# A change to a kernel

A Trainium2 kernel in Tile for eight cores. Each change is traced through the code before it is run; then its result is given, and at the end why.

## The inputs

From the reference program:

~~~python
kernel_name = 'mk_recurrent_d2_jaxref_r8_e3ce61'
~~~

The reference program's inputs, by name, type and shape, before any split over the cores:

~~~text
L0_attn_x: bfloat16 [16, 256, 128]
L0_attn_phazor: bfloat16 [128, 2]
L0_attn_phazor_init: bfloat16 [128, 2]
L0_attn_last_conv_re: bfloat16 [128]
L0_attn_last_conv_im: bfloat16 [128]
L0_ffn_router_w: bfloat16 [128, 32]
L0_ffn_w_gate: bfloat16 [32, 128, 96]
L0_ffn_w_up: bfloat16 [32, 128, 96]
L0_ffn_w_down: bfloat16 [32, 96, 128]
L0_ffn_sh_gate: bfloat16 [128, 256]
L0_ffn_sh_up: bfloat16 [128, 256]
L0_ffn_sh_down: bfloat16 [256, 128]
L0_ffn_sh_gate_w: bfloat16 [128, 1]
L1_attn_wq: bfloat16 [128, 128]
L1_attn_bq: bfloat16 [128]
L1_attn_wk: bfloat16 [128, 128]
L1_attn_bk: bfloat16 [128]
L1_attn_wv: bfloat16 [128, 128]
L1_attn_bv: bfloat16 [128]
L1_ffn_w_gate: bfloat16 [8, 128]
L1_ffn_w_fc: bfloat16 [8, 64, 128]
L1_ffn_w_proj: bfloat16 [8, 128, 64]
~~~

## The kernel

This version passes the check below.

~~~python
import concourse.bass as bass
import concourse.tile as tile
from concourse import mybir
from concourse.replica_groups import get_cc_xor_peer_info
F32 = mybir.dt.float32
F16 = mybir.dt.float16
BF16 = mybir.dt.bfloat16
ALU = mybir.AluOpType
ACT = mybir.ActivationFunctionType
AX = mybir.AxisListType
EPS = 1e-5
def input_shard_spec():
    return {"L0_attn_x": (("core_a", "core_b", "hbm"), None, None)}
def bc(ap, shape):
    return ap.broadcast_to(shape)
def kernel(tc, ins, outs):
    nc = tc.nc
    out = outs[0][:, :, :]
    ins = {k: v[tuple(slice(None) for _ in v.shape)] for k, v in ins.items()}
    V, S, G, T, Y = nc.vector, nc.scalar, nc.gpsimd, nc.tensor, nc.sync
    mul, add, sub = ALU.mult, ALU.add, ALU.subtract
    with (
        tc.sbuf_pool(name="w", bufs=1) as wp,
        tc.sbuf_pool(name="work", bufs=1) as sp,
        tc.sbuf_pool(name="loop", bufs=8) as lp,
        tc.psum_pool(name="pg", bufs=2) as pg,
        tc.psum_pool(name="pu", bufs=3) as pu,
        tc.psum_pool(name="po", bufs=1) as po,
        tc.psum_pool(name="pm", bufs=2) as pm,
        tc.manual_schedule(),
    ):
        def ps(shape, dt=F32):
            return pm.tile(shape, dt, tag="m", name="m")
        def gtile(shape=(128, 512), dt=F32):
            return pg.tile(list(shape), dt, tag="g", name="g")
        def utile(shape=(128, 512), dt=F32):
            return pu.tile(list(shape), dt, tag="u", name="u")
        x = sp.tile([128, 4, 128], BF16, name="x")
        rw = wp.tile([128, 33], BF16, name="rw")
        pz = wp.tile([128, 6], BF16, name="pz")
        Y.dma_start(out=x[:].rearrange("p (b s) d -> p b (s d)", b=2),
                    in_=ins["L0_attn_x"].rearrange("b (p s) d -> p b (s d)", s=2))
        S.dma_start(out=rw[:, 0:32], in_=ins["L0_ffn_router_w"][:, :])
        Y.dma_start(out=pz[:, 0:2], in_=ins["L0_attn_phazor"][:, :])
        S.dma_start(out=rw[:, 32:33], in_=ins["L0_ffn_sh_gate_w"][:, :])
        S.preload_act_table_set("natural_log_exp_and_others")
        idf = wp.tile([128, 128], F32, name="idf")
        G.memset(idf[:], 0.0)
        G.affine_select(out=idf[:], in_=idf[:], compare_op=ALU.not_equal, fill=1.0, base=0,
                        pattern=[[-1, 128]], channel_multiplier=1)
        G.dma_start(out=pz[:, 2:4], in_=ins["L0_attn_phazor_init"][:, :])
        wg = wp.tile([128, 32, 96], BF16, name="wg")
        wu = wp.tile([128, 32, 96], BF16, name="wu")
        wd = wp.tile([128, 4, 768], BF16, name="wd")
        wdv = ins["L0_ffn_w_down"].flatten_outer_dims()
        wgv = ins["L0_ffn_w_gate"].rearrange("e h i -> h e i")
        wuv = ins["L0_ffn_w_up"].rearrange("e h i -> h e i")
        def load_group(q, n=1):
            es = slice(8 * q, 8 * q + 8)
            Y.dma_start(out=wg[:, es, :], in_=wgv[:, es, :])
            Y.dma_start(out=wu[:, es, :], in_=wuv[:, es, :])
            if n:
                Y.dma_start(out=wd[:, q:q + n, :], in_=wdv[768 * q:768 * (q + n), :].rearrange("(q p c) h -> p q (c h)", c=6, q=n))
        load_group(0)
        load_group(1)
        Y.dma_start(out=pz[:, 4:5], in_=ins["L0_attn_last_conv_re"][:].unsqueeze(1))
        Y.dma_start(out=pz[:, 5:6], in_=ins["L0_attn_last_conv_im"][:].unsqueeze(1))
        shg = wp.tile([128, 256], BF16, name="shg")
        shu = wp.tile([128, 256], BF16, name="shu")
        shd = wp.tile([128, 2, 128], BF16, name="shd")
        wqkv = wp.tile([128, 3, 128], BF16, name="wqkv")
        bq = wp.tile([128, 1], BF16, name="bq")
        bv = wp.tile([128, 128], BF16, name="bv")
        nidb = wp.tile([128, 128], BF16, name="nidb")
        G.memset(nidb[:], 0.0)
        G.affine_select(out=nidb[:], in_=nidb[:], compare_op=ALU.not_equal, fill=-1.0, base=0,
                        pattern=[[-1, 128]], channel_multiplier=1)
        fcn = wp.tile([128, 4, 128], BF16, name="fcn")
        pjn = wp.tile([128, 8, 64], BF16, name="pjn")
        rg1 = wp.tile([8, 128], BF16, name="rg1")
        def load_rest():
            load_group(2, 2)
            load_group(3, 0)
            Y.dma_start(out=shg[:], in_=ins["L0_ffn_sh_gate"][:, :])
            Y.dma_start(out=shu[:], in_=ins["L0_ffn_sh_up"][:, :])
            Y.dma_start(out=shd[:], in_=ins["L0_ffn_sh_down"].rearrange("(c p) h -> p c h", p=128))
            Y.dma_start(out=wqkv[:, 0, :], in_=ins["L1_attn_wq"][:, :])
            Y.dma_start(out=wqkv[:, 1, :], in_=ins["L1_attn_wk"][:, :])
            Y.dma_start(out=wqkv[:, 2, :], in_=ins["L1_attn_wv"][:, :])
            Y.dma_start(out=bq[:], in_=ins["L1_attn_bq"][:].unsqueeze(1))
            Y.dma_start(out=bv[:], in_=bc(ins["L1_attn_bv"][:].unsqueeze(0), [128, 128]))
            Y.dma_start(out=fcn[:], in_=ins["L1_ffn_w_fc"].flatten_outer_dims().rearrange("(p c) h -> p c h", c=4))
            Y.dma_start(out=pjn[:], in_=ins["L1_ffn_w_proj"].rearrange("e h i -> h e i"))
            Y.dma_start(out=rg1[:], in_=ins["L1_ffn_w_gate"][:, :])
        onesb = wp.tile([128, 128], BF16, name="onesb")
        V.memset(onesb[:], 1.0)
        warm = wp.tile([128, 512], BF16, name="warm")
        V.memset(warm[:], 0.0)
        negc = wp.tile([128, 128], BF16, name="negc")
        V.memset(negc[:], -1.0 / 128.0)
        epst = wp.tile([128, 1], F32, name="epst")
        V.memset(epst[:], EPS)
        half = wp.tile([128, 1], F32, name="half")
        V.memset(half[:], -0.5)
        euler = wp.tile([128, 1], F32, name="euler")
        V.memset(euler[:], 2.718281828459045)
        idb = wp.tile([128, 128], BF16, name="idb")
        V.tensor_copy(out=idb[:], in_=idf[:])
        idh = wp.tile([128, 128], F16, name="idh")
        V.tensor_copy(out=idh[:], in_=idf[:])
        sel = wp.tile([128, 5, 128], F16, name="sel")
        V.tensor_copy(out=sel[:, 0:4, :].rearrange("k q (e r) -> k (q e) r", r=16),
                      in_=bc(idh[:, 0:32].unsqueeze(2), [128, 32, 16]))
        V.tensor_copy(out=sel[:, 4, :], in_=bc(idh[:, 32:33], [128, 128]))
        def warm_up(n, p_w):
            for _ in range(n):
                T.matmul(p_w, lhsT=onesb[:], rhs=warm[:], start=True, stop=True, skip_group_check=True)
        p_warm = utile()
        phf = sp.tile([128, 6], F32, name="phf")
        G.tensor_copy(out=phf[:, 0:2], in_=pz[:, 0:2])
        sc = sp.tile([128, 8], F32, name="sc")
        G.tensor_tensor(out=sc[:, 0:2], in0=phf[:, 0:2], in1=phf[:, 0:2], op=mul)
        G.tensor_tensor(out=sc[:, 2:3], in0=sc[:, 0:1], in1=sc[:, 1:2], op=add)
        X = sp.tile([128, 2, 2, 256], F32, name="X")
        TT = sp.tile([128, 2, 2, 2, 128], F32, name="TT")
        G.tensor_copy(out=phf[:, 2:4], in_=pz[:, 2:4])
        def unit_phazor():
            G.tensor_tensor(out=sc[:, 4:5], in0=sc[:, 3:4], in1=sc[:, 3:4], op=mul)
            G.tensor_tensor(out=sc[:, 4:5], in0=sc[:, 4:5], in1=sc[:, 2:3], op=mul)
            G.tensor_scalar(out=sc[:, 4:5], in0=sc[:, 4:5], scalar1=-0.5, scalar2=1.5, op0=mul, op1=add)
            G.tensor_tensor(out=sc[:, 5:6], in0=sc[:, 4:5], in1=sc[:, 3:4], op=mul)
            G.tensor_tensor(out=X[:, :, 0, 0], in0=phf[:, 0:2], in1=bc(sc[:, 5:6], [128, 2]), op=mul)
            G.tensor_tensor(out=TT[:, :, :, 0, 0], in0=bc(X[:, :, 0, 0].unsqueeze(1), [128, 2, 2]),
                            in1=bc(phf[:, 2:4].unsqueeze(2), [128, 2, 2]), op=mul)
            G.tensor_tensor(out=X[:, 0, 1, 0:1], in0=TT[:, 0, 0, 0, 0:1], in1=TT[:, 1, 1, 0, 0:1], op=add)
            G.tensor_tensor(out=X[:, 1, 1, 0:1], in0=TT[:, 0, 1, 0, 0:1], in1=TT[:, 1, 0, 0, 0:1], op=sub)
        dec = sp.tile([128, 1], F32, name="dec")
        def conv_scalars():
            G.tensor_copy(out=phf[:, 4:6], in_=pz[:, 4:6])
            G.tensor_scalar(out=phf[:, 5:6], in0=phf[:, 5:6], scalar1=-1.0, scalar2=0.0, op0=mul, op1=add)
        def level(k):
            n = 1 << k
            G.tensor_tensor(out=TT[:, :, :, :, 0:n].rearrange("p w a b t -> p w (a b) t"),
                            in0=bc(X[:, :, :, 0:n].rearrange("p a b t -> p (a b) t").unsqueeze(1), [128, 2, 4, n]),
                            in1=bc(X[:, :, 0, n - 1:n].unsqueeze(3), [128, 2, 4, n]), op=mul)
            G.tensor_tensor(out=X[:, 0, :, n:2 * n], in0=TT[:, 0, 0, :, 0:n], in1=TT[:, 1, 1, :, 0:n], op=sub)
            G.tensor_tensor(out=X[:, 1, :, n:2 * n], in0=TT[:, 0, 1, :, 0:n], in1=TT[:, 1, 0, :, 0:n], op=add)
        warm_up(4, p_warm[:])
        p_xt = ps([128, 4, 128], BF16)
        for j in range(4):
            T.transpose(p_xt[:, j, :], x[:, j, :], idb[:])
        xT = sp.tile([128, 512], BF16, name="xT")
        S.copy(out=xT[:], in_=p_xt[:].rearrange("p j t -> p (j t)"))
        st0 = sp.tile([128, 4, 6], F32, name="st0")
        mv0 = sp.tile([128, 4, 2], F32, name="mv0")
        rs0 = sp.tile([128, 4], F32, name="rs0")
        xn = sp.tile([128, 4, 128], F16, name="xn")
        mx0 = sp.tile([128, 4, 8], F32, name="mx0")
        ex = sp.tile([128, 4, 32], F32, name="ex")
        mk = sp.tile([128, 4, 32], F32, name="mk")
        cw = sp.tile([128, 4, 33], F16, name="cw")
        z0 = sp.tile([128, 4], F32, name="z0")
        zs = sp.tile([128, 4], F32, name="zs")
        cwT = sp.tile([128, 512], F16, name="cwT")
        V.memset(cwT[:], 0.0)
        cwb = sp.tile([128, 5, 512], F16, name="cwb")
        xnT = sp.tile([128, 512], F16, name="xnT")
        for j in range(3):
            V.bn_stats(out=st0[:, j, :], in_=x[:, j, :])
        p_cs = ps([128, 32])
        T.matmul(p_cs[:], lhsT=negc[:], rhs=rw[:, 0:32], start=True, stop=True)
        rwh = wp.tile([128, 2, 32], BF16, name="rwh")
        V.tensor_copy(out=rwh[:, 0, :], in_=p_cs[:])
        V.bn_stats(out=st0[:, 3, :], in_=x[:, 3, :])
        V.tensor_tensor(out=rwh[:, 1, :], in0=p_cs[:], in1=rwh[:, 0, :], op=sub)
        for j in range(4):
            V.bn_aggr(out=mv0[:, j, :], in_=st0[:, j, :])
        S.activation(out=rs0[:], in_=mv0[:, :, 1], func=ACT.Ln, bias=epst[:])
        S.activation(out=sc[:, 6:7], in_=sc[:, 2:3], func=ACT.Ln)
        S.activation(out=rs0[:], in_=rs0[:], func=ACT.Exp, scale=-0.5)
        S.activation(out=sc[:, 3:4], in_=sc[:, 6:7], func=ACT.Exp, scale=-0.5)
        S.activation(out=sc[:, 7:8], in_=sc[:, 6:7], func=ACT.Exp, scale=0.5)
        S.activation(out=dec[:], in_=sc[:, 7:8], func=ACT.Exp, scale=-1.0)
        warm_up(1, p_warm[:])
        p_lg = ps([128, 4, 32])
        for j in range(4):
            for k in range(3):
                T.matmul(p_lg[:, j, :], lhsT=xT[:, 128 * j:128 * j + 128], rhs=rw[:, 0:32] if k == 2 else rwh[:, k, :],
                         start=(j == 0 and k == 0), stop=(k == 2), skip_group_check=True)
        for j in range(4):
            V.max(out=mx0[:, j, :], in_=p_lg[:, j, :])
        V.tensor_tensor(out=ex[:], in0=p_lg[:], in1=bc(mx0[:, :, 0:1], [128, 4, 32]), op=sub)
        V.tensor_tensor(out=ex[:], in0=ex[:], in1=bc(rs0[:].unsqueeze(2), [128, 4, 32]), op=mul)
        S.activation(out=ex[:], in_=ex[:], func=ACT.Exp)
        S.preload_act_table_set("silu_and_others")
        for j in range(3):
            V.tensor_scalar(out=xn[:, j, :], in0=x[:, j, :], scalar1=mv0[:, j, 0:1], scalar2=rs0[:, j:j + 1],
                            op0=sub, op1=mul)
        G.tensor_scalar(out=xn[:, 3, :], in0=x[:, 3, :], scalar1=mv0[:, 3, 0:1], scalar2=rs0[:, 3:4], op0=sub, op1=mul)
        unit_phazor()
        warm_up(3, p_warm[:])
        p_xn = [utile([128, 2, 128], F16), gtile([128, 2, 128], F16)]
        for j in range(4):
            T.transpose(p_xn[j // 2][:, j % 2, :], xn[:, j, :], idh[:])
        V.tensor_copy(out=xnT[:, 0:256], in_=p_xn[0][:].rearrange("p j t -> p (j t)"))
        V.tensor_copy(out=xnT[:, 256:512], in_=p_xn[1][:].rearrange("p j t -> p (j t)"))
        p_gt = None
        def shared_gate():
            nonlocal p_gt
            p_gt = ps([128, 4])
            for j in range(4):
                T.matmul(p_gt[:, j:j + 1], lhsT=xnT[:, 128 * j:128 * j + 128], rhs=rw[:, 32:33],
                         start=(j == 0), stop=True, skip_group_check=True)
        def shared_gate2():
            S.activation(out=z0[:], in_=p_gt[:], func=ACT.Tanh, scale=0.5)
            V.tensor_scalar(out=cw[:, :, 32], in0=z0[:], scalar1=0.5, scalar2=0.5, op0=mul, op1=add)
        def routing2():
            V.tensor_tensor(out=mk[:], in0=p_lg[:], in1=bc(mx0[:, :, 3:4], [128, 4, 32]), op=ALU.is_ge)
            V.tensor_tensor(out=ex[:], in0=ex[:], in1=mk[:], op=mul)
            V.tensor_reduce(out=zs[:], in_=ex[:], axis=AX.X, op=add)
            V.reciprocal(out=zs[:], in_=zs[:])
            V.tensor_tensor(out=cw[:, :, 0:32], in0=ex[:], in1=bc(zs[:].unsqueeze(2), [128, 4, 32]), op=mul)
        def routing3():
            p_cw = ps([33, 4, 128], F16)
            for j in range(4):
                T.transpose(p_cw[:, j, :], cw[:, j, :], idh[:])
            V.tensor_copy(out=cwT[0:33, :], in_=p_cw[:].rearrange("p j t -> p (j t)"))
        def spread(q):
            p_b = ps([128, 512])
            T.matmul(p_b[:], lhsT=sel[:, q, :], rhs=cwT[:], start=True, stop=True)
            S.copy(out=cwb[:, q, :], in_=p_b[:])
        ax = sp.tile([128, 2, 2, 256], F32, name="ax")
        gs = sp.tile([128, 2, 2, 256], F32, name="gs")
        sT = sp.tile([128, 512], F32, name="sT")
        def conv_ax():
            xv = xnT[:].rearrange("d (b s p) -> d b p s", b=2, s=2)
            for c in range(2):
                G.tensor_tensor(out=ax[:, c].rearrange("d b (p s) -> d b p s", s=2), in0=xv,
                                in1=bc(X[:, c, 1:2, :].rearrange("d o (p s) -> d o p s", s=2), [128, 2, 128, 2]), op=mul)
        def conv_scan(c, b):
            V.tensor_tensor_scan(out=gs[:, c, b, :], data0=bc(dec[:], [128, 256]), data1=ax[:, c, b, :],
                                 initial=phf[:, 4 + c:5 + c], op0=mul, op1=add)
        def conv_post():
            for c in range(2):
                G.tensor_tensor(out=ax[:, c], in0=gs[:, c], in1=bc(X[:, c, 0:1, :], [128, 2, 256]), op=mul)
        def conv_sum():
            G.tensor_tensor(out=sT[:].rearrange("d (b s p) -> d b p s", b=2, s=2),
                            in0=ax[:, 0].rearrange("d b (p s) -> d b p s", s=2),
                            in1=ax[:, 1].rearrange("d b (p s) -> d b p s", s=2), op=add)
        AW = wp.tile([128, 256], F16, name="AW")
        A, wvT = AW[:, 0:128], AW[:, 128:256]
        cr = wp.tile([128, 9], F32, name="cr")
        cbd = wp.tile([128, 128], F16, name="cbd")
        onesh = wp.tile([128, 256], F16, name="onesh")
        cb, rgT = cr[:, 0:1], cr[:, 1:9]
        fcT = wp.tile([128, 512], BF16, name="fcT")
        pjT = wp.tile([128, 4, 128], BF16, name="pjT")
        v = wp.tile([128, 4, 129], F16, name="v")
        V.memset(v[:, :, 128:129], 4.0)
        rgc = wp.tile([8, 128], F32, name="rgc")
        rgm = wp.tile([8, 1], F32, name="rgm")
        def prep_r():
            V.tensor_reduce(out=rgm[:], in_=rg1[:], axis=AX.X, op=add)
            V.tensor_scalar(out=rgm[:], in0=rgm[:], scalar1=-1.0 / 128.0, scalar2=None, op0=mul)
            V.tensor_scalar(out=rgc[:], in0=rg1[:], scalar1=rgm[:], scalar2=None, op0=add)
        def prep_a():
            p_a = gtile([128, 265])
            T.matmul(p_a[:, 256:257], lhsT=wqkv[:, 1, :], rhs=bq[:], start=True, stop=True, skip_group_check=True)
            T.matmul(p_a[:, 257:265], lhsT=rgc[:], rhs=idf[0:8, 0:8], start=False, stop=True, skip_group_check=True)
            T.matmul(p_a[:, 0:128], lhsT=wqkv[:, 0, :], rhs=wqkv[:, 1, :], start=False, stop=True, skip_group_check=True)
            T.matmul(p_a[:, 128:256], lhsT=wqkv[:, 2, :], rhs=idb[:], start=False, stop=True, skip_group_check=True)
            S.copy(out=cr[:], in_=p_a[:, 256:265])
            S.copy(out=AW[:], in_=p_a[:, 0:256])
        def prep_f():
            p_f = gtile([128, 4, 128], BF16)
            for c in range(4):
                T.transpose(p_f[:, c, :], fcn[:, c, :], idb[:])
            S.copy(out=fcT[:], in_=p_f[:].rearrange("p c h -> p (c h)"))
        def prep_p():
            p_p = gtile([128, 4, 128], BF16)
            for c in range(4):
                T.transpose(p_p[:, c, :], pjn[:].rearrange("p e i -> p (e i)")[:, c:c + 509:4], idb[:])
            return p_p
        NCH = 26
        COPY_U = {1, 3, 7, 11, 13, 14, 15, 16, 17, 19, 21, 22, 24, 25}
        POOL_B = {12, 18}
        p_o = po.tile([128, 4, 128], F32, name="p_o")
        acts, mids = {}, {}
        def wslice(w, sh, c):
            if c >= 24:
                return sh[:, 128 * (c - 24):128 * (c - 23)]
            f0 = 768 * (c // 6) + c % 6
            return w[:].rearrange("h e i -> h (e i)")[:, f0:f0 + 763:6]
        gus, pair_md, last = {}, {}, []
        def up_mm(c):
            p_g, p_u = gtile(), utile()
            T.matmul(p_g[:], lhsT=wslice(wg, shg, c), rhs=xnT[:], start=True, stop=True)
            T.matmul(p_u[:], lhsT=wslice(wu, shu, c), rhs=xnT[:], start=True, stop=True)
            gus[c] = p_g, p_u
        def up_ew(c):
            p_g, p_u = gus[c]
            if c % 2 == 0:
                pair_md[c] = lp.tile([128, 2, 512], F16, tag="md2", name="md2", bufs=5)
            md = pair_md[c - c % 2][:, c % 2, :]
            if c in COPY_U:
                si = lp.tile([128, 512], F16, tag="sh", name="sh", bufs=3)
                uu = lp.tile([128, 512], F16, tag="uu", name="uu", bufs=3)
                if c >= 24:
                    S.copy(out=uu[:], in_=p_u[:])
                S.activation(out=si[:], in_=p_g[:], func=ACT.Silu)
                if c < 24:
                    S.copy(out=uu[:], in_=p_u[:])
                if c >= 24:
                    (G if c == 24 else V).tensor_tensor(out=md, in0=uu[:], in1=cwb[:, 4, :], op=mul)
                    last.append((c, si, md))
                else:
                    V.tensor_tensor(out=md, in0=si[:], in1=uu[:], op=mul)
            else:
                si = lp.tile([128, 512], F32, tag="si", name="si", bufs=4)
                S.activation(out=si[:], in_=p_g[:], func=ACT.Silu)
                if c == 0:
                    shared_gate2()
                V.tensor_tensor(out=md, in0=p_u[:], in1=si[:], op=mul)
            mids[c] = md
        def weigh(c):
            at = lp.tile([128, 2, 512], F16, tag="at2", name="at2", bufs=5)
            acts[c], acts[c + 1] = at[:, 0, :], at[:, 1, :]
            q = c // 6
            (G if c in POOL_B else V).tensor_tensor(out=at[:], in0=pair_md[c][:], op=mul,
                                                    in1=bc(cwb[:, q:q + 1, :], [128, 2, 512]))
        def down(c):
            if c >= 24:
                wsrc = shd[:, c - 24, :]
            else:
                wsrc = wd[:, c // 6, 128 * (c % 6):128 * (c % 6) + 128]
            for j in range(4):
                T.matmul(p_o[:, j, :], lhsT=acts[c][:, 128 * j:128 * j + 128], rhs=wsrc,
                         start=(c == 0 and j == 0), stop=(c == 24), skip_group_check=True)
        LAGD = 6
        load_rest()
        for c in range(NCH):
            up_mm(c)
            if c == 0:
                for k in range(8):
                    level(k)
                    if k == 5:
                        conv_scalars()
                conv_ax()
            if c == 0:
                shared_gate()
                routing2()
            if c == 2:
                routing3()
            if c == 4:
                weigh(0)
            if c == 24:
                weigh(22)
            up_ew(c)
            if c in (3, 5, 9, 15, 21):
                spread(c // 6 + (c > 3))
            if c % 2 and 4 < c < 25:
                weigh(c - 3)
            if c == 21:
                conv_sum()
            if c in (14, 15, 16, 17):
                conv_scan((c - 14) // 2, (c - 14) % 2)
            if c == 17:
                conv_post()
            if c % 2 and c >= LAGD + 1:
                down(c - LAGD - 1)
                down(c - LAGD)
        for c, si, md in last[::-1]:
            acts[c] = lp.tile([128, 512], F16, tag="at", name="at")[:]
            V.tensor_tensor(out=acts[c], in0=si[:], in1=md, op=mul)
        prep_r()
        down(20)
        down(21)
        p_s = ps([128, 4, 128])
        def conv_out(js):
            for j in js:
                T.transpose(p_s[:, j, :], sT[:, 128 * j:128 * j + 128], idf[:])
        conv_out((0, 1))
        for c in (22, 23, 25, 24):
            down(c)
        conv_out((2, 3))
        def t4(name, shape, dt=F32):
            return sp.tile(shape, dt, name=name)
        g0, x1 = t4("g0", [128, 4, 128]), t4("x1", [128, 4, 128])
        st1, mv1 = t4("st1", [128, 4, 6]), t4("mv1", [128, 4, 2])
        rs1 = t4("rs1", [128, 4])
        xn1 = t4("xn1", [128, 4, 128], F16)
        x1T = t4("x1T", [128, 512], F16)
        x1Tf = t4("x1Tf", [128, 512])
        tT = t4("tT", [128, 512], F16)
        HB = [slice(0, 2), slice(2, 4)]
        HT = [slice(0, 256), slice(256, 512)]
        def flat(ap):
            return ap.rearrange("p j t -> p (j t)")
        G.memset(onesh[:], 1.0)
        for b in range(2):
            S.activation(out=g0[:, HB[b], :], in_=p_o[:, HB[b], :], func=ACT.Silu)
        prep_a()
        G.tensor_scalar(out=cbd[:], in0=idh[:], scalar1=cb, scalar2=None, op0=mul)
        prep_f()
        p_p = prep_p()
        every = [sp.tile([128, 8, 256], BF16, name="every%d" % b) for b in range(2)]
        p_x1 = [ps([128, 2, 128]), utile([128, 2, 128])]
        p_q = [utile() for _ in range(2)]
        p_l1 = po.tile([128, 4, 8], F32, name="p_o")
        p_t = [gtile([128, 2, 128], F16) for _ in range(2)]
        x1h = t4("x1h", [128, 4, 128], BF16)
        mx1, ms, dd, mk1 = t4("mx1", [128, 4, 8]), t4("ms", [128, 4]), t4("dd", [128, 4, 8]), t4("mk1", [128, 4, 8])
        cw1 = t4("cw1", [128, 4, 8], F16)
        hs = [t4("hs%d" % b, [128, 4, 256], F16) for b in range(2)]
        p_h = [[None] * 2, [None] * 2]
        def norm_stats(b):
            for j in (2 * b, 2 * b + 1):
                V.bn_stats(out=st1[:, j, :], in_=x1[:, j, :])
                T.transpose(p_x1[b][:, j - 2 * b, :], x1[:, j, :], idf[:])
            for j in (2 * b, 2 * b + 1):
                V.bn_aggr(out=mv1[:, j, :], in_=st1[:, j, :])
            V.tensor_scalar(out=rs1[:, HB[b]], in0=mv1[:, HB[b], 1], scalar1=EPS, scalar2=None, op0=add)
            G.tensor_tensor(out=rs1[:, HB[b]], in0=rs1[:, HB[b]], in1=bc(half[:], [128, 2]), op=ALU.pow)
            S.copy(out=x1Tf[:, HT[b]], in_=flat(p_x1[b][:]))
        def norm(eng, j):
            eng.tensor_scalar(out=xn1[:, j, :], in0=x1[:, j, :], scalar1=mv1[:, j, 0:1], scalar2=rs1[:, j:j + 1],
                              op0=sub, op1=mul)
        def logits(j):
            T.matmul(p_l1[:, j, :], lhsT=x1Tf[:, 128 * j:128 * j + 128], rhs=rgT, start=(j == 0), stop=True, skip_group_check=True)
        def transposed(b):
            for j in range(2):
                T.transpose(p_t[b][:, j, :], xn1[:, 2 * b + j, :], idh[:])
            V.tensor_copy(out=x1T[:, HT[b]], in_=flat(p_t[b][:]))
        def scores_in(b):
            T.matmul(p_q[b][:, 0:256], lhsT=A, rhs=x1T[:, HT[b]], start=False, stop=True)
        def scores_in2(b):
            copy = S.copy if b == 0 else V.tensor_copy
            copy(out=tT[:, HT[b]], in_=p_q[b][:, 0:256])
        def hidden(b, p, tile_):
            p_h[b][p] = tile_([128, 2, 256])
            for i in range(2):
                c = 2 * p + i
                T.matmul(p_h[b][p][:, i, :], lhsT=fcT[:, 128 * c:128 * c + 128], rhs=x1T[:, HT[b]],
                         start=(i == 0), stop=True, skip_group_check=True)
        def gelu(b, p):
            S.activation(out=hs[b][:, HB[p], :], in_=p_h[b][p][:], func=ACT.Gelu)
        isc = float(128 ** -0.5)
        nmx = t4("nmx", [128, 4], BF16)
        PT = t4("PT", [128, 2, 2, 256], F16)
        p_sc, p_st, p_av = [None] * 2, [None] * 2, [None] * 2
        def scores(b):
            p_sc[b] = utile([128, 2, 256])
            for j in range(2):
                q0 = 256 * b + 128 * j
                T.matmul(p_sc[b][:, j, :], lhsT=tT[:, q0:q0 + 128], rhs=x1T[:, HT[b]],
                         start=(j == 0), stop=True, skip_group_check=True)
        def scores_t(b):
            p_st[b] = utile([128, 2, 256])
            for k in range(2):
                k0 = 256 * b + 128 * k
                T.matmul(p_st[b][:, k, :], lhsT=x1T[:, k0:k0 + 128], rhs=tT[:, HT[b]], start=(k == 0), stop=False, skip_group_check=True)
        def row_max(b):
            V.tensor_reduce(out=nmx[:, HB[b]], in_=p_sc[b][:], axis=AX.X, op=ALU.max)
        def less_max_mm(b):
            for k in range(2):
                for j in range(2):
                    T.matmul(p_st[b][:, k, 128 * j:128 * j + 128], lhsT=bc(nmx[:, 2 * b + j:2 * b + j + 1], [128, 128]),
                             rhs=nidb[:], start=False, stop=True, skip_group_check=True)
        def less_max(b):
            S.activation(out=PT[:, b], in_=p_st[b][:], func=ACT.Exp, scale=isc)
        cw1b = t4("cw1b", [128, 4, 8, 16], F16)
        ha = [t4("ha%d" % b, [128, 4, 256], F16) for b in range(2)]
        p_o1 = [None] * 2
        def ffn(b, cs):
            V.tensor_tensor(out=ha[b][:, cs, :], in0=bc(p_e[:, b:b + 1, :], [128, cs.stop - cs.start, 256]), in1=hs[b][:, cs, :], op=mul)
        def ffn_down(b, p):
            for i in range(2):
                for j in range(2):
                    T.matmul(p_o1[b][:, j, :], lhsT=ha[b][:, 2 * p + i, 128 * j:128 * j + 128], rhs=pjT[:, 2 * p + i, :],
                             start=(p == 0 and i == 0 and j == 0), stop=(p == 1 and i == 1), skip_group_check=True)
        def attend(b):
            p_av[b] = utile([128, 2, 129])
            for j in range(2):
                for k in range(2):
                    T.matmul(p_av[b][:, j, :], lhsT=PT[:, b, k, 128 * j:128 * j + 128], rhs=v[:, 2 * b + k, :],
                             start=(j == 0 and k == 0), stop=(k == 1), skip_group_check=True)
        V.tensor_tensor(out=x1[:, HB[0], :], in0=p_s[:, HB[0], :], in1=g0[:, HB[0], :], op=mul)
        V.tensor_tensor(out=x1[:, HB[0], :], in0=x1[:, HB[0], :], in1=x[:, HB[0], :], op=add)
        V.tensor_tensor(out=x1[:, HB[1], :], in0=p_s[:, HB[1], :], in1=g0[:, HB[1], :], op=mul)
        G.tensor_tensor(out=x1[:, HB[1], :], in0=x1[:, HB[1], :], in1=x[:, HB[1], :], op=add)
        norm_stats(0)
        warm_up(2, p_q[0][:])
        S.copy(out=pjT[:], in_=p_p[:])
        norm_stats(1)
        S.preload_act_table_set("gelu_and_others")
        for b in range(2):
            T.matmul(p_q[b][:, 0:256], lhsT=cbd[:], rhs=onesh[:], start=True, stop=False)
        logits(0)
        logits(1)
        norm(V, 0)
        norm(V, 1)
        V.max(out=mx1[:, 0, :], in_=p_l1[:, 0, :])
        V.max(out=mx1[:, 1, :], in_=p_l1[:, 1, :])
        transposed(0)
        logits(2)
        logits(3)
        scores_in(0)
        scores_in2(0)
        norm(V, 2)
        norm(G, 3)
        G.tensor_copy(out=x1h[:], in_=x1[:])
        hidden(0, 0, ps)
        gelu(0, 0)
        V.max(out=mx1[:, 2, :], in_=p_l1[:, 2, :])
        V.max(out=mx1[:, 3, :], in_=p_l1[:, 3, :])
        V.tensor_tensor(out=ms[:], in0=mx1[:, :, 0], in1=mx1[:, :, 1], op=add)
        V.tensor_tensor(out=mk1[:], in0=p_l1[:], in1=bc(mx1[:, :, 1:2], [128, 4, 8]), op=ALU.is_ge)
        V.scalar_tensor_tensor(out=dd[:], in0=p_l1[:], scalar=2.0, in1=bc(ms[:].unsqueeze(2), [128, 4, 8]), op0=mul, op1=sub)
        transposed(1)
        V.tensor_tensor(out=dd[:], in0=dd[:], in1=bc(rs1[:].unsqueeze(2), [128, 4, 8]), op=mul)
        hidden(0, 1, ps)
        p_v = po.tile([128, 4, 128], F32, name="p_o")
        def values(b):
            for j in (2 * b, 2 * b + 1):
                T.matmul(p_v[:, j, :], lhsT=x1T[:, 128 * j:128 * j + 128], rhs=wvT, start=(j == 0), stop=True, skip_group_check=True)
        def values2(b):
            V.tensor_tensor(out=v[:, HB[b], 0:128], in0=p_v[:, HB[b], :], in1=bc(bv[:].unsqueeze(1), [128, 2, 128]), op=add)
        values(0)
        values2(0)
        scores_in(1)
        hidden(1, 0, gtile)
        scores(0)
        gelu(0, 1)
        S.activation(out=dd[:], in_=dd[:], func=ACT.Tanh, scale=0.5)
        scores_in2(1)
        V.scalar_tensor_tensor(out=cw1[:], in0=dd[:], scalar=1.0, in1=mk1[:], op0=add, op1=mul)
        G.tensor_copy(out=cw1b[:].rearrange("p j e r -> p (j e) r"),
                      in_=bc(cw1[:].rearrange("p j e -> p (j e)").unsqueeze(2), [128, 32, 16]))
        row_max(0)
        hidden(1, 1, gtile)
        gelu(1, 0)
        gelu(1, 1)
        S.preload_act_table_set("exp_and_others")
        scores(1)
        row_max(1)
        values(1)
        scores_t(0)
        p_e = ps([128, 2, 256], F16)
        for j in range(4):
            T.transpose(p_e[:, j // 2, 128 * (j % 2):128 * (j % 2) + 128], cw1b[:, j].rearrange("p e r -> p (e r)"), idh[:])
        less_max_mm(0)
        scores_t(1)
        p_o1[0] = gtile([128, 2, 128])
        ffn(0, HB[0])
        ffn_down(0, 0)
        ffn(0, HB[1])
        ffn_down(0, 1)
        less_max_mm(1)
        ffn(1, slice(0, 4))
        values2(1)
        th, w1, rZ = t4("th", [128, 4, 128], F16), t4("w1", [128, 4, 128], F16), t4("rZ", [128, 4])
        y, avn = t4("y", [128, 4, 128], F16), t4("avn", [128, 2, 128], F16)
        mine = [sp.tile([128, 256], BF16, name="mine%d" % b) for b in range(2)]
        less_max(0)
        S.activation(out=th[:, HB[0], :], in_=p_o1[0][:], func=ACT.Tanh, scale=0.25)
        less_max(1)
        attend(0)
        p_o1[1] = gtile([128, 2, 128])
        ffn_down(1, 0)
        ffn_down(1, 1)
        S.activation(out=th[:, HB[1], :], in_=p_o1[1][:], func=ACT.Tanh, scale=0.25)
        attend(1)
        def gated(b):
            V.scalar_tensor_tensor(out=w1[:, HB[b], :], in0=th[:, HB[b], :], scalar=1.0, in1=p_o1[b][:], op0=add, op1=mul)
        def inverse(b):
            V.reciprocal(out=rZ[:, HB[b]], in_=p_av[b][:, :, 128])
        def total(b):
            V.tensor_tensor(out=mine[b][:], in0=flat(y[:, HB[b], :]), in1=flat(x1h[:, HB[b], :]), op=add)
        gated(0)
        inverse(0)
        for j in range(2):
            V.scalar_tensor_tensor(out=y[:, j, :], in0=p_av[0][:, j, 0:128], scalar=rZ[:, j:j + 1], in1=w1[:, j, :], op0=mul, op1=mul)
        inverse(1)
        for j in range(2):
            S.activation(out=avn[:, j, :], in_=p_av[1][:, j, 0:128], func=ACT.Identity, scale=rZ[:, 2 + j:3 + j])
        total(0)
        gated(1)
        V.tensor_tensor(out=y[:, HB[1], :], in0=avn[:], in1=w1[:, HB[1], :], op=mul)
        total(1)
        def to_rank0(arm, rank):
            base = arm.logical - arm.logical % 8
            return get_cc_xor_peer_info(base + rank, rank, node_id_4=arm.node_id_4)
        ov = out.flatten_outer_dims().rearrange("(r b p s) d -> b p r (s d)", p=128, b=2, s=2)
        engines = [mybir.EngineType.Pool, mybir.EngineType.SP, mybir.EngineType.Activation]
        with tc.collective(replica_groups=[list(range(8))], shared_outs=[every[0][:], every[1][:]], sems=2) as cc:
            for arm in tc.SwitchCoreId(engines):
                rank = arm.logical % 8
                if rank:
                    to = to_rank0(arm, rank)
                    for b in range(2):
                        cc.remote_dma(every[b][:, rank, :], mine[b][:], remote_sem=cc.sems[b], pid=to.peer_pid,
                                      routing_id=to.peer_routing_id, dma_engine_mask=to.peer_dma_mask)
                else:
                    n = sum(bin(to_rank0(arm, r).peer_dma_mask).count("1") for r in range(1, 8))
                    cc.wait_entry_barrier(synchronizes=[every[0][:]])
                    for b in range(2):
                        S.dma_start(out=ov[b][:, 0, :], in_=mine[b][:])
                        cc.wait_inc(cc.sems[b], n, acquire=[every[b][:]])
                        Y.dma_start(out=ov[b][:, 1:8, :], in_=every[b][:, 1:8, :])
~~~

## The check

Each version is built for the chip and then run in the instruction-level simulator with its race detector on. The run must end, and the outputs must be finite and agree with the reference within bounds. A version can fail by a data race, a semaphore race, a deadlock, NaN or inf, wrong values, a read of memory that it has not written, or a refusal by the build. The simulator fills memory that was never written with NaN and refuses most reads of bytes that still belong to an earlier tile. Tile gives a tile its slot at its first write; tiles of one tag take their slots in the order in which the code first writes them, while other ready work may be reordered; a deadlock over slots is found when the kernel is built.

## Change 1, to the kernel above

~~~diff
--- before.py
+++ after.py
@@ -282,7 +282,7 @@
                 T.transpose(p_p[:, c, :], pjn[:].rearrange("p e i -> p (e i)")[:, c:c + 509:4], idb[:])
             return p_p
         NCH = 26
-        COPY_U = {1, 3, 7, 11, 13, 14, 15, 16, 17, 19, 21, 22, 24, 25}
+        COPY_U = {1, 3, 7, 9, 11, 13, 14, 15, 17, 19, 21, 22, 24, 25}
         POOL_B = {12, 18}
         p_o = po.tile([128, 4, 128], F32, name="p_o")
         acts, mids = {}, {}
@@ -362,7 +362,7 @@
                 weigh(c - 3)
             if c == 21:
                 conv_sum()
-            if c in (14, 15, 16, 17):
+            if c in (14, 15, 17):
                 conv_scan((c - 14) // 2, (c - 14) % 2)
             if c == 17:
                 conv_post()
~~~

### Trace

1. Hunk 1 edits the set `COPY_U`: 9 enters and 16 leaves, still 14 entries. It touches tags `sh`, `uu` (3 buffers each) and `si` (4 buffers), and decides which engine first reads `p_u` in chunks 9 and 16. Hunk 2 cuts 16 from `if c in (14, 15, 16, 17):`. It touches `gs`, through `conv_scan`, and readers `conv_post`, `conv_sum`.

2. Chunk 9 under hunk 1. `up_ew(9)` now takes `if c in COPY_U`: `si` [128,512] F16 from `sh`, `uu` F16, `S.activation(out=si[:], in_=p_g[:], func=ACT.Silu)`, then `S.copy(out=uu[:], in_=p_u[:])` since 9 < 24, then `V.tensor_tensor(out=md, in0=si[:], in1=uu[:], op=mul)`. Is `md` still written? c is odd, so `md = pair_md[8][:, 1, :]`; chunk 8 created that tile. The write is there and `weigh(8)`, called at c=11, reads it afterwards. All operands are SBUF for VectorE and PSUM to SBUF for ScalarE, which the Trainium skill's PSUM page allows. Closed.

3. Chunk 16 under hunk 1. The other branch runs: `si` F32 from tag `si`, Silu from `p_g`, then `V.tensor_tensor(out=md, in0=p_u[:], in1=si[:], op=mul)`. Does VectorE take two PSUM tensors? No: `si` is SBUF, so one PSUM input only. `md` is half 0 of a fresh `md2` tile, and c=17 fills half 1 before `weigh(16)` at c=19. Closed.

4. Could the slot rotation lock up? Tag `sh` now goes 1, 3, 7, 9, 11, 13, 14, 15, 17, and so on. With three slots, chunk 11 reuses chunk 3's counted back three: 11 follows 3, 7, 9, so it waits for chunk 3's product, long issued. Chunk 17 follows 13, 14, 15, and waits for chunk 13's product. Each product is issued in the same `up_ew` call, before the next tile. At the tail, 22, 24 and 25 are the last three; 24 and 25 hold their `si` until the loop over `last`, and no later `sh` tile is asked for. Tag `si` runs 12, 16, 18, 20, 23 with four slots, each freed by its own product. No cycle arises.

5. Hunk 2, run by hand. `conv_scan((c - 14) // 2, (c - 14) % 2)`: c=14 gives (0, 0); c=15 gives (0, 1); c=16 used to give (1, 0); c=17 gives (1, 1). With 16 gone, the executed calls are (0,0), (0,1), (1,1).

6. Who writes `gs[:, 1, 0, :]` now? The tile is `gs = sp.tile([128, 2, 2, 256], F32, name="gs")`. Its only writer in the code is `V.tensor_tensor_scan(out=gs[:, c, b, :], ...)` in `conv_scan`. There is no memset of `gs`. The four quarters are 256 F32 each, 1024 bytes per partition; bytes 2048 to 3071 of the tile now have no writer.

7. Does anything read that quarter? At c=17, after `conv_scan(1, 1)`, `conv_post()` runs `G.tensor_tensor(out=ax[:, c], in0=gs[:, c], in1=bc(X[:, c, 0:1, :], [128, 2, 256]), op=mul)` for c = 0 and 1. For c = 1, `gs[:, 1]` spans both b = 0 and b = 1, so GpSimd reads all 256 unwritten elements in all 128 partitions. For c = 0 both halves are written by the scans at 14 and 15.

8. Could the bytes hold something harmless from an earlier tile? Pool `sp` has `bufs=1` and `gs` is a sole tile of its name, so no earlier tile of that tag filled them. They are never written, and the simulator has NaN there. Could the product be unused? `conv_sum` adds `ax[:, 1]` into `sT`, covering batch 0, columns 0 to 255; `conv_out((0, 1))` transposes those into `p_s`, and `x1[:, HB[0], :]` multiplies them into the residual, reaching `mine[0]` and the output. So the missing data matters and is not masked.

9. Does the removed scan take a wait with it? Tile derives dependencies from accesses; the remaining ones on `ax` and `gs` are still tracked, so no race or stuck wait follows.

10. Weighing: hunk 1 holds up as a consistent swap of evacuation routes. Hunk 2 drops one of four scans while its reader still covers all four quarters. The read in `conv_post` is certain on every schedule and comes before any NaN can show in a result; NaN in the output would be its consequence. The forecast is a failure by reading never-written memory, `gs[:, 1, 0, :]`, with NaN on the way as the alternative name for it.

Verdict before the run: it reads memory that it has not written, or goes out of bounds (chance of passing: 2 in 100).

### Result

The version read memory that it had not written, or went out of bounds.

~~~text
concourse.bass_interp.WorkerFailure: Worker process crashed during simulation: 1 (exit code 1), 2 (exit code 1), 3 (exit code 1), 4 (exit code 1), 5 (exit code 1), 6 (exit code 1), 7 (exit code 1), 8 (exit code 1)
Worker 1 raised RuntimeError: Attempt to read data for sbuf tensor gs_275 (id: 53) accessed memory that's partially uninitialized
(The other workers' errors are in this exception's `raised`, and on stderr.)
~~~

## Trying a fix

Steps 5 to 7 of the trace found this fault. The message's `gs_275` is the tile `gs`, and its "partially uninitialized" part is `gs[:, 1, 0, :]`, bytes 2048 to 3071 per partition. The scan at c = 16 must return; the swap in `COPY_U` can stay.

~~~diff
--- before.py
+++ after.py
@@ -363,5 +363,5 @@
             if c == 21:
                 conv_sum()
-            if c in (14, 15, 17):
+            if c in (14, 15, 16, 17):
                 conv_scan((c - 14) // 2, (c - 14) % 2)
             if c == 17:
~~~

With 16 back, the four calls of `conv_scan` write all four quarters of `gs` before `conv_post` reads them. What remains of the change is 9 for 16 in `COPY_U`: three `sh` and `uu` slots, each freed by a product in its own chunk, and an F16 instead of an F32 Silu in chunk 9, the reverse in chunk 16. The set keeps 14 entries and no tile size changes. A small rounding shift or a slot order is the remaining risk, and it is slight. Chance of passing: 95 in 100.

The patched version passed the check.

The pass confirms that the fourth scan was all that was missing, and that the swap of 9 for 16 in `COPY_U` holds without hunk 2; the patched version was not run on a chip. The patch cures the fault and gives up hunk 2. The forecast's "each freed by a product in its own chunk" is false for the `sh` tiles of chunks 24 and 25, read in the later loop over `last`.

## Why change 1 failed

The rule that decides the case is in the stated check: a version fails by a read of memory that it has not written. Before the change, `if c in (14, 15, 16, 17):` made one call of `conv_scan` for each pair of `c` and `b`, all no later than the `conv_post()` of c = 17.

A chip would be harmed too: the code carries those values through `ax`, `sT`, `p_s` and `x1` into the output, so whatever lay in SBUF would enter batch 0.

The trace in hindsight. Steps 5 to 7 decided it. The result bears out step 8's answer that nothing had written those bytes.

Step 1 is false in "readers `conv_post`, `conv_sum`" of `gs`: `conv_sum` reads `ax[:, 0]` and `ax[:, 1]`; only `conv_post` reads `gs`.

Step 4 is false in "Tag `si` runs 12, 16, 18, 20, 23" if that is taken as the whole run: the 12 chunks outside the 14-entry set are 0, 2, 4, 5, 6, 8, 10, 12, 16, 18, 20, 23. It is also false in "Each product is issued in the same `up_ew` call": for 24 and 25 the read of `si` comes in the later loop over `last`, as the same step then says. The patched version passed with this order of slots, so neither slip hid a lock-up.

To carry over. When a change drops one value from a loop condition whose body writes one slice of a buffer, list the slices still written and compare them with the full range that each later read covers.
